# A change to a kernel

A Trainium2 kernel in raw Bass. Each change is traced through the code before it is run; then its result is given, and at the end why.

## The inputs

From the reference program:

~~~python
kernel_name = 'mk_adj_preln_d2_adj_r2_13f6dd'
~~~

The reference program's inputs, by name, type and shape:

~~~text
x: float32 [2048, 512]
adj: float32 [2048, 2048]
L0_gnn_adj_scaling_factor: float32 []
L0_gnn_weight: float32 [512, 512]
L0_gnn_wgt_alpha: float32 []
L0_gnn_act_alpha: float32 []
L0_gnn_act_alpha2: float32 []
~~~

## The kernel

This version passes the check below.

~~~python
import numpy as np
import concourse.bass as bass
from concourse import mybir
from contextlib import ExitStack
P = 128
N = 2048
D = 512
T = N // P
KD = D // P
W = N // 2
B = W // P
UNITS = 2 * T
PAIR = 2 * N
ACT_LEVELS = 2 ** 4 - 1
WGT_LEVELS = 2 ** 3 - 1
SA = 256.0
SG = 256.0
SZ = 32.0
GROUPS = (0, 4, 10, T)
MAGIC = 1.5 * 2.0 ** 23
EPS = 1e-5
SPILL = 7
def gnn_kernel(nc, x, adj, adj_scale, weight, wgt_alpha, act_alpha, act_alpha2, out):
    f32, f16 = mybir.dt.float32, mybir.dt.float16
    ALU, ACT = mybir.AluOpType, mybir.ActivationFunctionType
    ds = bass.ds
    ctx = ExitStack()
    with ctx:
        def sb(name, cols, dt=f32):
            return ctx.enter_context(nc.sbuf_tensor(name, [P, cols], dt))
        def pb(name, cols, dt=f32):
            return ctx.enter_context(nc.psum_tensor(name, [P, cols], dt))
        def sem(name):
            return ctx.enter_context(nc.semaphore(name))
        z_dram = nc.dram_tensor("z_spill", [T - SPILL, P, 2 * D], f16, kind="Internal").ap()
        at = sb("at", T * PAIR, f16)
        feat = sb("feat", T * D)
        featp = feat[:, :].bitcast(f16)
        small = sb("small", T * D, f16)
        a_in = sb("a_in", 4 * W)
        split = sb("split", 2 * 2 * W, f16)
        tmp = sb("tmp", 2 * D)
        tmpp = tmp[:, :].bitcast(f16)
        ident = sb("ident", P, f16)
        mean_of = sb("mean_of", P)
        scal = sb("scal", 4)
        rec = sb("rec", 4)
        cst = sb("cst", 8)
        c_act, c_sup, c_out, c_wgt = cst[:, 0:1], cst[:, 1:2], cst[:, 2:3], cst[:, 3:4]
        pos_magic, neg_magic = cst[:, 4:5], cst[:, 5:6]
        st = sb("st", 4 * 6)
        mv = sb("mv", T * 2)
        mv3 = mv[:, :].rearrange("p (t two) -> p t two", two=2)
        agg = sb("agg", 2)
        pause = sb("pause", 1)
        mean = sb("mean", T)
        var = sb("var", 2 * T)
        inv = sb("inv", 2 * T)
        nt1 = sb("nt1", 2 * T)
        nt2 = sb("nt2", 2 * T)
        rowsum = sb("rowsum", UNITS)
        mask = sb("mask", T)
        rd = sb("rd", T)
        cz = sb("cz", T)
        wstat = sb("wstat", 4)
        neg_mean = wstat[:, 2:3]
        def late(tile, off, cols, dt):
            v = at[:, tile * PAIR + off:tile * PAIR + off + cols * (2 if dt == f32 else 1)]
            return v.bitcast(f32) if dt == f32 else v
        acc = late(15, 0, N, f32)
        w_raw = late(14, 0, KD * D, f32)
        w_int = late(13, 0, KD * D, f16)
        hq = [late(13, 2048 + 1024 * k, 2 * D, f16) for k in range(2)]
        xq = [late(12, 2048 * k, 2 * D, f32) for k in range(2)]
        sq = [late(11, 2048 * k, 2 * D, f32) for k in range(2)]
        hT = [late(10, 1024 * k, 2 * D, f16) for k in range(2)]
        ps_t = [pb(f"ps_t{k}", W, f16) for k in range(2)]
        ps_u = pb("ps_u", 2 * D)
        ps_uh = ps_u[:, :].bitcast(f16)
        ps_p = pb("ps_p", 2 * D)
        ps_m = pb("ps_m", D)
        def t_bank(q, part):
            return ps_t[part][:, :] if q % 2 == 0 else ps_uh[:, part * W:(part + 1) * W]
        def sup_banks(m):
            return ps_u if m % 2 == 0 else ps_p
        scal_in = sem("scal_in")
        w_in = sem("w_in")
        x_in = [sem(f"x_in{n}") for n in range(T // 2)]
        a_arr = [sem(f"a_arr{k}") for k in range(4)]
        x1_stored = sem("x1_stored")
        z_stored = [sem("z_stored0"), sem("z_stored1")]
        z_back = [sem(f"z_back{k}") for k in range(T - SPILL)]
        x1_back = [sem("x1_back0"), sem("x1_back1")]
        out_stored = [sem("out_stored0"), sem("out_stored1")]
        consts = sem("consts")
        chain = sem("chain")
        cst_ready = sem("cst_ready")
        var_ready = sem("var_ready")
        sd_ready = sem("sd_ready")
        wst_ready = sem("wst_ready")
        neg_mean_ready = sem("neg_mean_ready")
        wst_ps = sem("wst_ps")
        w_ready = sem("w_ready")
        xq_ready = sem("xq_ready")
        hq_ready = sem("hq_ready")
        hT_ps = sem("hT_ps")
        hT_ready = sem("hT_ready")
        sup_ps = sem("sup_ps")
        sup_out = sem("sup_out")
        sup_clamped = sem("sup_clamped")
        sq_ready = sem("sq_ready")
        hi_ready = sem("hi_ready")
        lo_ready = sem("lo_ready")
        thi_ps = sem("thi_ps")
        tlo_ps = sem("tlo_ps")
        athi = sem("athi")
        atlo = sem("atlo")
        acc_done = sem("acc_done")
        col_ps = sem("col_ps")
        prod_done = sem("prod_done")
        prod_free = sem("prod_free")
        gt_ready = sem("gt_ready")
        ghi = sem("ghi")
        g_ready = sem("g_ready")
        sum_ready = sem("sum_ready")
        shi = sem("shi")
        slo = sem("slo")
        half_used = sem("half_used")
        zhi = sem("zhi")
        y_done = sem("y_done")
        block = ctx.enter_context(nc.Block())
        adj_cols = adj.rearrange("(j p) c -> p j c", p=P)
        x_tiles = x.rearrange("(t p) d -> p t d", p=P)
        out_tiles = out.rearrange("(t p) d -> p t d", p=P)
        feat3 = feat[:, :].rearrange("p (t d) -> p t d", d=D)
        def unit_in(k):
            return a_in[:, k * W:(k + 1) * W]
        def part(k, lo):
            return split[:, (2 * k + lo) * W:(2 * k + lo + 1) * W]
        def at_half(r, lo, h):
            return at[:, ds(r * PAIR + lo * N + h * W, W)]
        def at_block(r, lo, j):
            return at[:, ds(r * PAIR + lo * N + j * P, P)]
        def g_part(t, lo):
            return featp[:, ds(t * 2 * D + lo * D, D)]
        def z_part(j, lo):
            if j < SPILL:
                return small[:, (2 * j + lo) * D:(2 * j + lo + 1) * D]
            return g_part(j - SPILL, lo)
        @block.sync
        def _(sp):
            def load_x(n):
                sp.dma_start(feat3[:, 2 * n:2 * n + 2, :], x_tiles[:, 2 * n:2 * n + 2, :]).then_inc(x_in[n], 16)
            load_x(0)
            sp.dma_start(w_raw.rearrange("p (k d) -> p k d", d=D),
                         weight.rearrange("(k p) d -> p k d", p=P)).then_inc(w_in, 16)
            load_x(1)
            for n, v in enumerate((adj_scale, wgt_alpha, act_alpha, act_alpha2)):
                sp.dma_start(scal[:, n:n + 1], v.partition_broadcast(P)).then_inc(scal_in, 16)
            for n in range(2, T // 2):
                load_x(n)
            def rows(lot, k):
                sp.dma_start(unit_in(k), adj[ds((2 * lot + k // 2) * P, P), (k % 2) * W:(k % 2 + 1) * W])\
                  .then_inc(a_arr[k], 16)
            for k in range(4):
                rows(0, k)
            with sp.Fori(1, UNITS // 4) as lot:
                for k in range(4):
                    sp.wait_ge(hi_ready, 4 * lot + k - 3)
                    sp.wait_ge(lo_ready, 4 * lot + k - 3)
                    sp.wait_ge(acc_done, 4 * lot + k - 3)
                    rows(lot, k)
            def store_x1(n, t, k):
                sp.wait_ge(prod_free, 2 + t + k)
                if not (isinstance(n, int) and n == 0):
                    sp.wait_ge(x1_stored, 16 * n)
                sp.dma_start(out_tiles[:, ds(t, k), :], feat3[:, ds(t, k), :]).then_inc(x1_stored, 16)
            store_x1(0, 0, 4)
            store_x1(1, 4, 4)
            def columns(lot, k):
                sp.dma_start(unit_in(k).rearrange("p (j c) -> p j c", c=P),
                             adj_cols[:, (k % 2) * B:(k % 2 + 1) * B, ds((2 * lot + k // 2) * P, P)])\
                  .then_inc(a_arr[k], 16)
            for k in range(4):
                sp.wait_ge(hi_ready, UNITS - 3 + k)
                sp.wait_ge(lo_ready, UNITS - 3 + k)
                sp.wait_ge(acc_done, UNITS - 3 + k)
                columns(0, k)
            with sp.Fori(0, 4) as k:
                store_x1(k + 2, 2 * k + 8, 2)
            def spill(m, n):
                sp.wait_ge(prod_free, 18 + m + 1)
                sp.dma_start(z_dram[ds(m - SPILL, 1), :, :].rearrange("a p d -> p (a d)"),
                             tmpp[:, n * 2 * D:(n + 1) * 2 * D]).then_inc(z_stored[n], 16)
            def sum_lot(c, last, spills):
                for k in range(4):
                    if not last:
                        sp.wait_ge(slo, 4 * c + k + 1)
                        columns(c + 1, k)
                    if spills and k == 1:
                        spill(2 * c - 1, 1)
                if spills:
                    spill(2 * c, 0)
            with sp.Fori(0, 4) as c:
                sum_lot(c, False, False)
            with sp.Fori(4, 7) as c:
                sum_lot(c, False, True)
            sum_lot(7, True, True)
            spill(T - 1, 1)
            for k in range(T - SPILL):
                m = SPILL + k
                sp.wait_ge(half_used, UNITS - 1 if k < B else UNITS)
                sp.wait_ge(z_stored[m % 2], 16 * ((m - SPILL) // 2 + 1))
                sp.dma_start(featp[:, k * 2 * D:(k + 1) * 2 * D], z_dram[k]).then_inc(z_back[k], 16)
            def load_x1(t, n):
                sp.dma_start(a_in[:, n * D:(n + 1) * D], out[ds(t * P, P), :]).then_inc(x1_back[n], 16)
            def store_out(t, n):
                sp.wait_ge(prod_free, 34 + t + 1)
                sp.dma_start(out[ds(t * P, P), :], a_in[:, (2 + n) * D:(3 + n) * D]).then_inc(out_stored[n], 16)
            sp.wait_ge(slo, UNITS)
            sp.wait_ge(x1_stored, 16 * 6)
            for n in range(2):
                load_x1(n, n)
            with sp.Fori(0, T // 2 - 1) as c:
                for n in range(2):
                    store_out(2 * c + n, n)
                    load_x1(2 * c + n + 2, n)
            for n in range(2):
                store_out(T - 2 + n, n)
            for n in range(2):
                sp.wait_ge(out_stored[n], 16 * (T // 2))
        @block.gpsimd
        def _(pool):
            nc.gpsimd.memset(mean_of[:, :], 1.0 / P).then_inc(consts, 1)
            nc.gpsimd.memset(ident[:, :], 0.0).then_inc(consts, 1)
            pool.wait_ge(consts, 2)
            nc.gpsimd.affine_select(out=ident[:, :], in_=ident[:, :], compare_op=ALU.not_equal, fill=1.0,
                                    base=0, pattern=[[-1, P]], channel_multiplier=1).then_inc(consts, 1)
            def accumulate(lot, k, first):
                half = acc[:, (k % 2) * W:(k % 2 + 1) * W]
                pool.wait_ge(a_arr[k], 16 * (lot + 1))
                if first and k < 2:
                    nc.gpsimd.tensor_copy(half, unit_in(k)).then_inc(acc_done, 1)
                else:
                    pool.wait_ge(acc_done, 4 * lot + k - 1)
                    nc.gpsimd.tensor_tensor(half, half, unit_in(k), ALU.add).then_inc(acc_done, 1)
            for n in range(T // 2):
                pool.wait_ge(sup_out, n + 1)
                nc.gpsimd.tensor_scalar(sq[n % 2], sq[n % 2], MAGIC + ACT_LEVELS, MAGIC,
                                        ALU.min, ALU.max).then_inc(sup_clamped, 1)
                pool.wait_ge(sup_clamped, n + 1)
                nc.gpsimd.tensor_scalar(small[:, 2 * n * D:2 * (n + 1) * D], sq[n % 2], -MAGIC, 1.0,
                                        ALU.add, ALU.mult).then_inc(sq_ready, 1)
                if 2 <= n < 6:
                    accumulate(0, n - 2, True)
            with pool.Fori(1, UNITS // 4) as lot:
                for k in range(4):
                    accumulate(lot, k, False)
        @block.scalar
        def _(act):
            def root(n, a, b):
                act.wait_ge(var_ready, n)
                nc.scalar.activation(nt1[:, a:b] if isinstance(a, int) else nt1[:, ds(a, b)],
                                     var[:, a:b] if isinstance(a, int) else var[:, ds(a, b)],
                                     ACT.Sqrt).then_inc(sd_ready, 1)
            act.wait_ge(w_in, 16)
            nc.scalar.activation(w_int, w_raw, ACT.Copy, accum_out=wstat[:, 0:1]).then_inc(wst_ready, 1)
            act.wait_ge(wst_ps, 1)
            nc.scalar.activation(neg_mean, ps_m[:, 0:1], ACT.Copy, scale=-1.0 / (KD * D)).then_inc(neg_mean_ready, 1)
            act.wait_ge(neg_mean_ready, 1)
            nc.scalar.activation(w_int, w_raw, ACT.Square, bias=neg_mean,
                                 accum_out=wstat[:, 1:2]).then_inc(wst_ready, 1)
            root(1, GROUPS[0], GROUPS[1])
            root(2, T, T + 1)
            root(3, GROUPS[1], GROUPS[2])
            def hi_rows(u, q, lot):
                act.wait_ge(a_arr[q % 4], 16 * (lot + 1))
                if not (isinstance(u, int) and u < 2):
                    act.wait_ge(thi_ps, u - 1)
                    act.wait_ge(lo_ready, u - 1)
                nc.scalar.activation(part(q % 2, 0), unit_in(q % 4), ACT.Copy, scale=SA,
                                     accum_out=rowsum[:, ds(u, 1)]).then_inc(hi_ready, 1)
            def hi_columns(u, r, q):
                act.wait_ge(thi_ps, u + 1)
                nc.scalar.activation(at_half(r, 0, q % 2), t_bank(q, 0), ACT.Copy).then_inc(athi, 1)
            for n in range(T // 2 + 2):
                if n < T // 2:
                    if n == 3:
                        root(4, GROUPS[2], GROUPS[3])
                    act.wait_ge(xq_ready, n + 1)
                    if n >= 2:
                        act.wait_ge(hT_ps, n - 1)
                    nc.scalar.activation(hq[n % 2], xq[n % 2], ACT.Relu, bias=neg_magic).then_inc(hq_ready, 1)
                if 1 <= n <= T // 2:
                    m = n - 1
                    act.wait_ge(hT_ps, m + 1)
                    if m >= 2:
                        act.wait_ge(sup_ps, m - 1)
                    nc.scalar.activation(hT[m % 2], ps_t[m % 2][:, :], ACT.Copy).then_inc(hT_ready, 1)
                if n in (5, 6):
                    hi_rows(n - 5, n - 5, 0)
                if n >= 2:
                    m = n - 2
                    act.wait_ge(sup_ps, m + 1)
                    if m >= 2:
                        act.wait_ge(sq_ready, m - 1)
                    nc.scalar.activation(sq[m % 2], sup_banks(m)[:, :], ACT.Identity,
                                         bias=pos_magic, scale=c_sup).then_inc(sup_out, 1)
                if n == T // 2:
                    hi_columns(0, 0, 0)
            with act.Fori(0, (UNITS - 4) // 4) as b:
                for q in range(4):
                    u = 4 * b + q + 2
                    hi_rows(u, q + 2, b + (q + 2) // 4)
                    hi_columns(u - 1, 2 * b + (q + 1) // 2, q + 1)
            for u in (UNITS - 2, UNITS - 1):
                hi_rows(u, u % 4, u // 4)
                if u == UNITS - 1:
                    act.wait_ge(col_ps, 1)
                hi_columns(u - 1, (u - 1) // 2, u - 1)
            hi_columns(UNITS - 1, T - 1, 1)
            root(5, 0, T + 8)
            def g_hi(first, stored, tiles):
                act.wait_ge(x1_stored, stored)
                for n in range(tiles):
                    act.wait_ge(gt_ready, first + n + 1)
                    nc.scalar.activation(g_part(first + n, 0), tmp[:, (n % 2) * D:(n % 2 + 1) * D],
                                         ACT.Relu).then_inc(ghi, 1)
            def sum_hi(c, k):
                v = 4 * c + k
                act.wait_ge(sum_ready, v + 1)
                if not (isinstance(c, int) and v < 2):
                    act.wait_ge(half_used, v - 1)
                nc.scalar.activation(part(k % 2, 0), unit_in(k), ACT.Copy).then_inc(shi, 1)
            g_hi(0, 16, 4)
            root(6, T + 8, T + 10)
            with act.Fori(1, 3) as k:
                g_hi(4 * k, 32 * k, 4)
                root(6 + k, 2 * k + T + 8, 2)
            sum_hi(0, 0)
            sum_hi(0, 1)
            g_hi(12, 80, 2)
            root(9, T + 14, T + 16)
            g_hi(14, 96, 2)
            def z_hi(m, k, spilled):
                act.wait_ge(half_used, 2 * m + 2)
                if spilled == 2:
                    act.wait_ge(z_stored[k], 8 * (m - SPILL - 1 + k))
                dst = tmpp[:, k * 2 * D:k * 2 * D + D] if spilled else small[:, ds(m * 2 * D, D)]
                nc.scalar.activation(dst, ps_p[:, k * D:(k + 1) * D], ACT.Copy,
                                     scale=cz[:, ds(m, 1)]).then_inc(zhi, 1)
            def act_sums(c, first, spilled):
                if not first:
                    sum_hi(c, 0)
                    sum_hi(c, 1)
                    z_hi(2 * c - 1, 1, spilled)
                sum_hi(c, 2)
                sum_hi(c, 3)
                z_hi(2 * c, 0, spilled)
            act_sums(0, True, 0)
            with act.Fori(1, 4) as c:
                act_sums(c, False, 0)
            act_sums(4, False, 1)
            with act.Fori(5, T // 2) as c:
                act_sums(c, False, 2)
            z_hi(T - 1, 1, 2)
        @block.vector
        def _(dve):
            count = [0]
            def link(ins):
                count[0] += 1
                ins.then_inc(chain, 1)
                dve.wait_ge(chain, count[0])
            def link_at(base, ins):
                ins.then_inc(chain, 1)
                dve.wait_ge(chain, base + 1)
                return base + 1
            def newton(n, a, w, base, extra=None):
                s = (lambda t: t[:, ds(a, w)])
                dve.wait_ge(sd_ready, n)
                base = link_at(base, nc.vector.reciprocal(s(inv), s(nt1)))
                base = link_at(base, nc.vector.tensor_tensor(s(nt2), s(inv), s(inv), ALU.mult))
                base = link_at(base, nc.vector.tensor_tensor(s(nt2), s(nt2), s(var), ALU.mult))
                base = link_at(base, nc.vector.tensor_scalar(s(nt2), s(nt2), -0.5, 1.5, ALU.mult, ALU.add))
                return link_at(base, nc.vector.tensor_tensor(s(inv), s(inv), s(nt2), ALU.mult))
            link(nc.vector.memset(pos_magic, MAGIC))
            nc.vector.memset(neg_magic, -MAGIC).then_inc(prod_free, 2)
            def row_stats(n):
                dve.wait_ge(x_in[n], 16)
                for t in (2 * n, 2 * n + 1):
                    last = nc.vector.bn_stats(st[:, 6 * (t % 4):6 * (t % 4) + 6], feat[:, t * D:(t + 1) * D])
                link(last)
                for t in (2 * n, 2 * n + 1):
                    last = nc.vector.bn_aggr(mv[:, 2 * t:2 * t + 2], st[:, 6 * (t % 4):6 * (t % 4) + 6])
                link(last)
            def group_var(a, b):
                nc.vector.tensor_scalar(var[:, a:b], mv3[:, a:b, 1], EPS, None, ALU.add).then_inc(var_ready, 1)
            def group_scale(n, a, b):
                count[0] = newton(n, a, b - a, count[0])
                link(nc.vector.tensor_scalar(rd[:, a:b], inv[:, a:b], c_act, None, ALU.mult))
            def quantise(n):
                if n >= 2:
                    dve.wait_ge(hq_ready, n - 1)
                for k in range(2):
                    t = 2 * n + k
                    last = nc.vector.tensor_scalar(xq[n % 2][:, k * D:(k + 1) * D], feat[:, t * D:(t + 1) * D],
                                                   mv[:, 2 * t:2 * t + 1], rd[:, t:t + 1],
                                                   ALU.subtract, ALU.mult)
                link(last)
                nc.vector.tensor_scalar(xq[n % 2], xq[n % 2], float(ACT_LEVELS), MAGIC, ALU.min, ALU.add)\
                  .then_inc(xq_ready, 1)
            row_stats(0)
            row_stats(1)
            group_var(GROUPS[0], GROUPS[1])
            dve.wait_ge(scal_in, 64)
            link(nc.vector.reciprocal(rec[:, :], scal[:, :]))
            nc.vector.tensor_scalar(c_act, rec[:, 2:3], float(ACT_LEVELS), None, ALU.mult)
            link(nc.vector.tensor_scalar(c_sup, scal[:, 2:3], scal[:, 1:2], 1.0 / WGT_LEVELS, ALU.mult, ALU.mult))
            nc.vector.tensor_scalar(c_sup, c_sup, rec[:, 3:4], None, ALU.mult)
            link(nc.vector.tensor_scalar(c_out, rec[:, 0:1], scal[:, 0:1], scal[:, 3:4], ALU.mult, ALU.mult))
            link(nc.vector.tensor_scalar(c_out, c_out, 1.0 / (ACT_LEVELS * SA), None, ALU.mult))
            row_stats(2)
            dve.wait_ge(wst_ps, 2)
            nc.vector.tensor_scalar(var[:, T:T + 1], ps_m[:, 1:2], float(P) / float(D * D - 1), None, ALU.mult)\
              .then_inc(var_ready, 1)
            group_scale(1, GROUPS[0], GROUPS[1])
            quantise(0)
            quantise(1)
            dve.wait_ge(var_ready, 2)
            count[0] = newton(2, T, 1, count[0])
            link(nc.vector.tensor_scalar(c_wgt, inv[:, T:T + 1], rec[:, 1:2], float(WGT_LEVELS), ALU.mult, ALU.mult))
            link(nc.vector.tensor_scalar(w_raw, w_raw, neg_mean, c_wgt, ALU.add, ALU.mult))
            link(nc.vector.tensor_scalar(w_raw, w_raw, float(WGT_LEVELS), -float(WGT_LEVELS), ALU.min, ALU.max))
            nc.vector.tensor_scalar(w_int, w_raw, MAGIC, MAGIC, ALU.add, ALU.subtract).then_inc(w_ready, 1)
            row_stats(3)
            row_stats(4)
            group_var(GROUPS[1], GROUPS[2])
            row_stats(5)
            group_scale(3, GROUPS[1], GROUPS[2])
            quantise(2)
            row_stats(6)
            quantise(3)
            row_stats(7)
            group_var(GROUPS[2], GROUPS[3])
            quantise(4)
            group_scale(4, GROUPS[2], GROUPS[3])
            for n in range(5, T // 2):
                quantise(n)
            def lo_rows(u, q):
                dve.wait_ge(hi_ready, u + 1)
                if not (isinstance(u, int) and u < 2):
                    dve.wait_ge(tlo_ps, u - 1)
                nc.vector.scalar_tensor_tensor(part(q % 2, 1), unit_in(q % 4), SA, part(q % 2, 0),
                                               ALU.mult, ALU.subtract).then_inc(lo_ready, 1)
            def lo_columns(u, r, q):
                dve.wait_ge(tlo_ps, u + 1)
                nc.vector.tensor_copy(at_half(r, 1, q % 2), t_bank(q, 1)).then_inc(atlo, 1)
            def x1_tile(r, bank, base):
                dve.wait_ge(prod_done, r + 1)
                xr = feat[:, ds(r * D, D)]
                nc.vector.scalar_tensor_tensor(xr, bank, c_out, xr, ALU.mult, ALU.add).then_inc(prod_free, 1)
                dve.wait_ge(prod_free, r + 3)
                nc.vector.memset(pause[:, :], 0.0)
                base = link_at(base, nc.vector.bn_stats(st[:, 0:6], xr))
                nc.vector.memset(pause[:, :], 0.0)
                base = link_at(base, nc.vector.bn_aggr(agg[:, :], st[:, 0:6]))
                nc.vector.tensor_copy(mean[:, ds(r, 1)], agg[:, 0:1])
                return link_at(base, nc.vector.tensor_scalar(var[:, ds(T + r, 1)], agg[:, 1:2], EPS, None, ALU.add))
            PER_TILE = 3
            def dve_rows(b, base):
                for q in range(4):
                    u = 4 * b + q + 2
                    lo_rows(u, q + 2)
                    lo_columns(u - 1, 2 * b + (q + 1) // 2, q + 1)
                    if q == 1 and not isinstance(b, int):
                        x1_tile(b - 1, ps_p[:, ds(((b - 1) % 2) * D, D)], base)
            lo_rows(0, 0)
            lo_rows(1, 1)
            lo_columns(0, 0, 0)
            dve_rows(0, None)
            base = count[0]
            with dve.Fori(1, (UNITS - 4) // 4) as b:
                dve_rows(b, base + PER_TILE * (b - 1))
            count[0] = base + PER_TILE * ((UNITS - 4) // 4 - 1)
            for u in (UNITS - 2, UNITS - 1):
                lo_rows(u, u)
                if u == UNITS - 1:
                    dve.wait_ge(col_ps, 1)
                lo_columns(u - 1, (u - 1) // 2, u - 1)
                if u == UNITS - 2:
                    count[0] = x1_tile(T // 2 - 2, ps_p[:, 0:D], count[0])
            lo_columns(UNITS - 1, T - 1, 1)
            rs3 = rowsum[:, :].rearrange("p (t two) -> p t two", two=2)
            link(nc.vector.tensor_tensor(nt2[:, 0:T], rs3[:, :, 0], rs3[:, :, 1], ALU.add))
            link(nc.vector.tensor_scalar(nt2[:, 0:T], nt2[:, 0:T], 0.5 / SA, 1.0, ALU.mult, ALU.add))
            link(nc.vector.scalar_tensor_tensor(nt2[:, 0:T], ps_m[:, 8:8 + T], 0.5 * P, nt2[:, 0:T],
                                                ALU.mult, ALU.add))
            link(nc.vector.tensor_scalar(mask[:, :], nt2[:, 0:T], 0.0, None, ALU.is_gt))
            link(nc.vector.tensor_scalar(var[:, 0:T], nt2[:, 0:T], 1e-30, None, ALU.max))
            count[0] = x1_tile(T // 2 - 1, ps_p[:, D:2 * D], count[0])
            nc.vector.memset(pause[:, :], 0.0).then_inc(var_ready, 1)
            count[0] = newton(5, 0, T + 8, count[0])
            link(nc.vector.tensor_tensor(inv[:, 0:T], inv[:, 0:T], mask[:, :], ALU.mult))
            link(nc.vector.tensor_scalar(cz[:, :], inv[:, 0:T], 0.5 * SZ / (SA * SG), None, ALU.mult))
            link(nc.vector.scalar_tensor_tensor(rd[:, 0:8], inv[:, T:T + 8], SG, inv[:, 0:8], ALU.mult, ALU.mult))
            def g_tiles(first, tiles):
                for a in range(0, tiles, 2):
                    for n in range(2):
                        t = first + a + n
                        if not (isinstance(first, int) and t < 2):
                            dve.wait_ge(g_ready, t - 1)
                        nc.vector.tensor_scalar(tmp[:, n * D:(n + 1) * D], feat[:, ds(t * D, D)],
                                                mean[:, ds(t, 1)], rd[:, ds(t, 1)],
                                                ALU.subtract, ALU.mult).then_inc(gt_ready, 1)
                    for n in range(2):
                        t = first + a + n
                        dve.wait_ge(ghi, t + 1)
                        nc.vector.scalar_tensor_tensor(g_part(t, 1), tmp[:, n * D:(n + 1) * D], 0.0, g_part(t, 0),
                                                       ALU.max, ALU.subtract).then_inc(g_ready, 1)
            def x1_pair(k, base):
                r = 2 * k + 8
                for n in range(2):
                    base = x1_tile(r + n, ps_p[:, n * D:(n + 1) * D], base)
                nc.vector.memset(pause[:, :], 0.0).then_inc(var_ready, 1)
                base = newton(6 + k, T + r, 2, base)
                return link_at(base, nc.vector.scalar_tensor_tensor(
                    rd[:, ds(r, 2)], inv[:, ds(T + r, 2)], SG, inv[:, ds(r, 2)], ALU.mult, ALU.mult))
            PER_PAIR = 12
            def sum_unit(c, k, diag_half, base):
                i, h = 2 * c + k // 2, k % 2
                u = unit_in(k)
                dve.wait_ge(a_arr[k], 16 * (UNITS // 4 + c + 1))
                dve.wait_ge(athi, UNITS)
                base = link_at(base, nc.vector.scalar_tensor_tensor(u, u, SA, at_half(i, 0, h), ALU.mult, ALU.add))
                last = nc.vector.tensor_tensor(u, u, at_half(i, 1, h), ALU.add)
                if h == diag_half:
                    base = link_at(base, last)
                    diag = a_in[:, ds(k * W + (i - B * h) * P, P)]
                    last = nc.vector.scalar_tensor_tensor(diag, ident[:, :], 2 * SA, diag, ALU.mult, ALU.add)
                last.then_inc(sum_ready, 1)
                return base
            def sum_lo(c, k):
                dve.wait_ge(shi, 4 * c + k + 1)
                nc.vector.tensor_tensor(part(k % 2, 1), unit_in(k), part(k % 2, 0), ALU.subtract).then_inc(slo, 1)
            g_tiles(0, 4)
            base = x1_pair(0, count[0])
            assert base == count[0] + PER_PAIR
            with dve.Fori(1, 3) as k:
                g_tiles(4 * k, 4)
                x1_pair(k, base + PER_PAIR * (k - 1))
            base = base + 2 * PER_PAIR
            dve.wait_ge(consts, 3)
            base = sum_unit(0, 0, 0, base)
            base = sum_unit(0, 1, 0, base)
            sum_lo(0, 0)
            sum_lo(0, 1)
            g_tiles(12, 2)
            base = x1_pair(3, base)
            g_tiles(14, 2)
            def z_lo(m, k, spilled):
                dve.wait_ge(zhi, m + 1)
                if spilled:
                    hi, lo = tmpp[:, k * 2 * D:k * 2 * D + D], tmpp[:, k * 2 * D + D:(k + 1) * 2 * D]
                else:
                    hi, lo = small[:, ds(m * 2 * D, D)], small[:, ds(m * 2 * D + D, D)]
                nc.vector.scalar_tensor_tensor(lo, ps_p[:, k * D:(k + 1) * D], cz[:, ds(m, 1)], hi,
                                               ALU.mult, ALU.subtract).then_inc(prod_free, 1)
            def dve_sums(c, first, spilled, diag_half, base):
                if not first:
                    base = sum_unit(c, 0, diag_half, base)
                    base = sum_unit(c, 1, diag_half, base)
                    sum_lo(c, 0)
                base = sum_unit(c, 2, diag_half, base)
                if not first:
                    sum_lo(c, 1)
                    z_lo(2 * c - 1, 1, spilled)
                base = sum_unit(c, 3, diag_half, base)
                sum_lo(c, 2)
                sum_lo(c, 3)
                z_lo(2 * c, 0, spilled)
                return base
            PER_LOT = 6
            base = dve_sums(0, True, False, 0, base)
            with dve.Fori(1, 4) as c:
                dve_sums(c, False, False, 0, base + PER_LOT * (c - 1))
            base = base + 3 * PER_LOT
            with dve.Fori(4, T // 2) as c:
                dve_sums(c, False, True, 1, base + PER_LOT * (c - 4))
            z_lo(T - 1, 1, True)
            def out_tile(c, n):
                t = 2 * c + n
                dve.wait_ge(y_done, t + 1)
                dve.wait_ge(x1_back[n], 16 * (c + 1))
                if not (isinstance(c, int) and c == 0):
                    dve.wait_ge(out_stored[n], 16 * c)
                nc.vector.scalar_tensor_tensor(a_in[:, (2 + n) * D:(3 + n) * D], ps_p[:, n * D:(n + 1) * D],
                                               1.0 / (SA * SZ), a_in[:, n * D:(n + 1) * D],
                                               ALU.mult, ALU.add).then_inc(prod_free, 1)
            for n in range(2):
                out_tile(0, n)
            with dve.Fori(1, T // 2) as c:
                for n in range(2):
                    out_tile(c, n)
        @block.tensor
        def _(pe):
            pe.wait_ge(consts, 3)
            for n in range(2):
                pe.wait_ge(wst_ready, n + 1)
                nc.tensor.matmul(ps_m[:, n:n + 1], mean_of[:, :], wstat[:, n:n + 1], start=True, stop=True)\
                  .then_inc(wst_ps, 1)
            def support(m):
                pe.wait_ge(hT_ready, m + 1)
                if m >= 2:
                    pe.wait_ge(sup_out, m - 1)
                ps = sup_banks(m)
                for t in range(2):
                    for k in range(KD):
                        last = nc.tensor.matmul(ps[:, t * D:(t + 1) * D],
                                                hT[m % 2][:, (t * KD + k) * P:(t * KD + k + 1) * P],
                                                w_int[:, k * D:(k + 1) * D], start=(k == 0), stop=(k == KD - 1))
                last.then_inc(sup_ps, 1)
            for n in range(T // 2):
                pe.wait_ge(hq_ready, n + 1)
                if n >= 2:
                    pe.wait_ge(hT_ready, n - 1)
                for k in range(2 * KD):
                    last = nc.tensor.transpose(ps_t[n % 2][:, k * P:(k + 1) * P], hq[n % 2][:, k * P:(k + 1) * P],
                                               ident[:, :])
                last.then_inc(hT_ps, 1)
                if n == 0:
                    pe.wait_ge(w_ready, 1)
                else:
                    support(n - 1)
            def turn(u, q):
                for lo, ready, freed, done in ((0, hi_ready, athi, thi_ps), (1, lo_ready, atlo, tlo_ps)):
                    pe.wait_ge(ready, u + 1)
                    if not (isinstance(u, int) and u < 2):
                        pe.wait_ge(freed, u - 1)
                    for k in range(B):
                        last = nc.tensor.transpose(t_bank(q, lo)[:, k * P:(k + 1) * P],
                                                   part(q % 2, lo)[:, k * P:(k + 1) * P], ident[:, :])
                    last.then_inc(done, 1)
            pe.wait_ge(hT_ready, T // 2)
            turn(0, 0)
            support(T // 2 - 1)
            pe.wait_ge(sup_out, T // 2 - 1)
            turn(1, 1)
            pe.wait_ge(sup_out, T // 2)
            pe.wait_ge(sq_ready, T // 2)
            def layer0(r, bank, js):
                if js[0] == 0:
                    pe.wait_ge(prod_free, r + 1)
                    pe.wait_ge(athi, 2 * r + 2)
                    pe.wait_ge(atlo, 2 * r + 2)
                for j in js:
                    for lo in range(2):
                        last = nc.tensor.matmul(bank, at_block(r, lo, j),
                                                small[:, j * D:(j + 1) * D],
                                                start=(j == 0 and lo == 0), stop=(j == T - 1 and lo == 1))
                if js[-1] == T - 1:
                    last.then_inc(prod_done, 1)
            with pe.Fori(0, (UNITS - 4) // 4) as b:
                for q in range(4):
                    turn(4 * b + q + 2, q)
                    layer0(b, ps_p[:, ds((b % 2) * D, D)], list(range(4 * q, 4 * q + 4)))
            turn(UNITS - 2, 0)
            layer0(T // 2 - 1, ps_p[:, D:2 * D], list(range(0, 8)))
            turn(UNITS - 1, 1)
            pe.wait_ge(acc_done, UNITS)
            for j in range(T):
                last = nc.tensor.matmul(ps_m[:, 8 + j:9 + j], acc[:, j * P:(j + 1) * P], mean_of[:, 0:1],
                                        start=True, stop=True)
            last.then_inc(col_ps, 1)
            layer0(T // 2 - 1, ps_p[:, D:2 * D], list(range(8, T)))
            with pe.Fori(T // 4, T // 2) as c:
                for k in range(2):
                    layer0(2 * c + k, ps_p[:, k * D:(k + 1) * D], list(range(T)))
            def second(c, k, first):
                v, i, n = 4 * c + k, 2 * c + k // 2, k // 2
                if k % 2 == 0:
                    pe.wait_ge(prod_free, T + 1 + i)
                pe.wait_ge(slo, v + 1)
                for b in range(B):
                    j = (k % 2) * B + b
                    if first:
                        pe.wait_ge(g_ready, j + 1)
                    for lo, g_lo in ((0, 0), (0, 1), (1, 0)):
                        last = nc.tensor.matmul(ps_p[:, n * D:(n + 1) * D], part(k % 2, lo)[:, b * P:(b + 1) * P],
                                                g_part(j, g_lo), start=(j == 0 and lo + g_lo == 0),
                                                stop=(j == T - 1 and lo == 1))
                last.then_inc(half_used, 1)
            for k in range(4):
                second(0, k, k < 2)
            with pe.Fori(1, T // 2) as c:
                for k in range(4):
                    second(c, k, False)
            def third(c, n, first):
                i = 2 * c + n
                pe.wait_ge(prod_free, 2 * T + 1 + i)
                for j in range(T):
                    if first and j >= SPILL:
                        pe.wait_ge(z_back[j - SPILL], 16)
                    for lo, z_lo in ((0, 0), (0, 1), (1, 0)):
                        last = nc.tensor.matmul(ps_p[:, n * D:(n + 1) * D], at_block(i, lo, j), z_part(j, z_lo),
                                                start=(j == 0 and lo + z_lo == 0), stop=(j == T - 1 and lo == 1))
                last.then_inc(y_done, 1)
            third(0, 0, True)
            third(0, 1, False)
            with pe.Fori(1, T // 2) as c:
                for n in range(2):
                    third(c, n, False)
_INS = ["x", "adj", "L0_gnn_adj_scaling_factor", "L0_gnn_weight", "L0_gnn_wgt_alpha", "L0_gnn_act_alpha",
        "L0_gnn_act_alpha2"]
def kernel(**inputs):
    import concourse.bacc as bacc
    from concourse.bass_utils import run_bass_kernel_spmd
    nc = bacc.Bacc("TRN2", target_bir_lowering=False, num_devices=1)
    arrays, args = {}, []
    for name in _INS:
        a = np.ascontiguousarray(inputs[name])
        if a.ndim == 0:
            a = a.reshape(1)
        arrays[f"in_{name}"] = a
        args.append(nc.dram_tensor(f"in_{name}", a.shape, mybir.dt.from_np(a.dtype), kind="ExternalInput").ap())
    args.append(nc.dram_tensor("out_0", (N, D), mybir.dt.float32, kind="ExternalOutput").ap())
    gnn_kernel(nc, *args)
    r = run_bass_kernel_spmd(nc, [arrays], core_ids=[0])
    return r.results[0]["out_0"]
~~~

## The check

Each version is built for the chip and then run in the instruction-level simulator with its race detector on. The run must end, and the outputs must be finite and agree with the reference within bounds. A version can fail by a data race, a semaphore race, a deadlock, NaN or inf, wrong values, a read of memory that it has not written, or a refusal by the build. The simulator fills memory that was never written with NaN and refuses most reads of bytes that still belong to an earlier tile. The race detector takes semaphore waits and drains, with what follows from them, as order. Queue order serves between TensorE's matmuls and transposes, except in the row-tile case below; on another engine it does not order a compute instruction's write after an earlier compute instruction's read, whatever the distance. It also counts as data races, when nothing orders them, two engines on one PSUM bank and 32-partition quadrant, reads included; two matmuls from different row tiles of one tiling mode into one bank and quadrant; and two Pool instructions in which different Q7 cores both read or both write the same 16 partitions, the cores being counted from each operand's start partition. A wait on an engine's compute instruction covers its earlier compute instructions. Most reads of SBUF or PSUM bytes last written under another tensor's name are refused, padding included.

## Change 1, to the kernel above

~~~diff
--- before.py
+++ after.py
@@ -47,7 +47,7 @@
         rec = sb("rec", 4)
         cst = sb("cst", 8)
         c_act, c_sup, c_out, c_wgt = cst[:, 0:1], cst[:, 1:2], cst[:, 2:3], cst[:, 3:4]
-        pos_magic, neg_magic = cst[:, 4:5], cst[:, 5:6]
+        pos_magic, neg_magic, b_wgt = cst[:, 4:5], cst[:, 5:6], cst[:, 6:7]
         st = sb("st", 4 * 6)
         mv = sb("mv", T * 2)
         mv3 = mv[:, :].rearrange("p (t two) -> p t two", two=2)
@@ -61,6 +61,7 @@
         rowsum = sb("rowsum", UNITS)
         mask = sb("mask", T)
         rd = sb("rd", T)
+        shift = sb("shift", T)
         cz = sb("cz", T)
         wstat = sb("wstat", 4)
         neg_mean = wstat[:, 2:3]
@@ -100,7 +101,12 @@
         wst_ready = sem("wst_ready")
         neg_mean_ready = sem("neg_mean_ready")
         wst_ps = sem("wst_ps")
+        w_scaled = sem("w_scaled")
+        w_clipped = sem("w_clipped")
         w_ready = sem("w_ready")
+        c_wgt_ready = sem("c_wgt_ready")
+        shift_ready = sem("shift_ready")
+        xn_ready = sem("xn_ready")
         xq_ready = sem("xq_ready")
         hq_ready = sem("hq_ready")
         hT_ps = sem("hT_ps")
@@ -240,14 +246,15 @@
                 half = acc[:, (k % 2) * W:(k % 2 + 1) * W]
                 pool.wait_ge(a_arr[k], 16 * (lot + 1))
                 if first and k < 2:
-                    nc.gpsimd.tensor_copy(half, unit_in(k)).then_inc(acc_done, 1)
+                    nc.gpsimd.tensor_scalar(half, unit_in(k), 0.0, 1.0, ALU.add, ALU.mult).then_inc(acc_done, 1)
                 else:
                     pool.wait_ge(acc_done, 4 * lot + k - 1)
                     nc.gpsimd.tensor_tensor(half, half, unit_in(k), ALU.add).then_inc(acc_done, 1)
+            pool.wait_ge(w_clipped, 1)
+            nc.gpsimd.tensor_scalar(w_raw, w_raw, MAGIC, 1.0, ALU.add, ALU.mult).then_inc(w_ready, 1)
+            pool.wait_ge(w_ready, 1)
+            nc.gpsimd.tensor_scalar(w_int, w_raw, -MAGIC, 1.0, ALU.add, ALU.mult).then_inc(w_ready, 1)
             for n in range(T // 2):
-                pool.wait_ge(sup_out, n + 1)
-                nc.gpsimd.tensor_scalar(sq[n % 2], sq[n % 2], MAGIC + ACT_LEVELS, MAGIC,
-                                        ALU.min, ALU.max).then_inc(sup_clamped, 1)
                 pool.wait_ge(sup_clamped, n + 1)
                 nc.gpsimd.tensor_scalar(small[:, 2 * n * D:2 * (n + 1) * D], sq[n % 2], -MAGIC, 1.0,
                                         ALU.add, ALU.mult).then_inc(sq_ready, 1)
@@ -272,7 +279,6 @@
                                  accum_out=wstat[:, 1:2]).then_inc(wst_ready, 1)
             root(1, GROUPS[0], GROUPS[1])
             root(2, T, T + 1)
-            root(3, GROUPS[1], GROUPS[2])
             def hi_rows(u, q, lot):
                 act.wait_ge(a_arr[q % 4], 16 * (lot + 1))
                 if not (isinstance(u, int) and u < 2):
@@ -283,6 +289,19 @@
             def hi_columns(u, r, q):
                 act.wait_ge(thi_ps, u + 1)
                 nc.scalar.activation(at_half(r, 0, q % 2), t_bank(q, 0), ACT.Copy).then_inc(athi, 1)
+            def normalise(n):
+                if n == 0 or 2 * n in GROUPS:
+                    act.wait_ge(shift_ready, 1 + GROUPS.index(2 * n))
+                if n >= 2:
+                    act.wait_ge(hq_ready, n - 1)
+                nc.scalar.activation(xq[n % 2][:, 0:D], feat[:, 2 * n * D:(2 * n + 1) * D], ACT.Identity,
+                                     bias=shift[:, 2 * n:2 * n + 1],
+                                     scale=rd[:, 2 * n:2 * n + 1]).then_inc(xn_ready, 1)
+            normalise(0)
+            act.wait_ge(c_wgt_ready, 1)
+            nc.scalar.activation(w_raw, w_raw, ACT.Identity, bias=b_wgt, scale=c_wgt).then_inc(w_scaled, 1)
+            root(3, GROUPS[1], GROUPS[2])
+            normalise(1)
             for n in range(T // 2 + 2):
                 if n < T // 2:
                     if n == 3:
@@ -291,14 +310,16 @@
                     if n >= 2:
                         act.wait_ge(hT_ps, n - 1)
                     nc.scalar.activation(hq[n % 2], xq[n % 2], ACT.Relu, bias=neg_magic).then_inc(hq_ready, 1)
+                    if n + 2 < T // 2:
+                        normalise(n + 2)
                 if 1 <= n <= T // 2:
                     m = n - 1
                     act.wait_ge(hT_ps, m + 1)
                     if m >= 2:
                         act.wait_ge(sup_ps, m - 1)
                     nc.scalar.activation(hT[m % 2], ps_t[m % 2][:, :], ACT.Copy).then_inc(hT_ready, 1)
-                if n in (5, 6):
-                    hi_rows(n - 5, n - 5, 0)
+                if n in (6, 7):
+                    hi_rows(n - 6, n - 6, 0)
                 if n >= 2:
                     m = n - 2
                     act.wait_ge(sup_ps, m + 1)
@@ -334,11 +355,11 @@
                 nc.scalar.activation(part(k % 2, 0), unit_in(k), ACT.Copy).then_inc(shi, 1)
             g_hi(0, 16, 4)
             root(6, T + 8, T + 10)
+            sum_hi(0, 0)
+            sum_hi(0, 1)
             with act.Fori(1, 3) as k:
                 g_hi(4 * k, 32 * k, 4)
                 root(6 + k, 2 * k + T + 8, 2)
-            sum_hi(0, 0)
-            sum_hi(0, 1)
             g_hi(12, 80, 2)
             root(9, T + 14, T + 16)
             g_hi(14, 96, 2)
@@ -398,17 +419,21 @@
             def group_scale(n, a, b):
                 count[0] = newton(n, a, b - a, count[0])
                 link(nc.vector.tensor_scalar(rd[:, a:b], inv[:, a:b], c_act, None, ALU.mult))
+                nc.vector.scalar_tensor_tensor(shift[:, a:b], mv3[:, a:b, 0], -1.0, rd[:, a:b],
+                                               ALU.mult, ALU.mult).then_inc(shift_ready, 1)
             def quantise(n):
                 if n >= 2:
                     dve.wait_ge(hq_ready, n - 1)
-                for k in range(2):
-                    t = 2 * n + k
-                    last = nc.vector.tensor_scalar(xq[n % 2][:, k * D:(k + 1) * D], feat[:, t * D:(t + 1) * D],
-                                                   mv[:, 2 * t:2 * t + 1], rd[:, t:t + 1],
-                                                   ALU.subtract, ALU.mult)
-                link(last)
+                t = 2 * n + 1
+                link(nc.vector.tensor_scalar(xq[n % 2][:, D:2 * D], feat[:, t * D:(t + 1) * D],
+                                             mv[:, 2 * t:2 * t + 1], rd[:, t:t + 1], ALU.subtract, ALU.mult))
+                dve.wait_ge(xn_ready, n + 1)
                 nc.vector.tensor_scalar(xq[n % 2], xq[n % 2], float(ACT_LEVELS), MAGIC, ALU.min, ALU.add)\
                   .then_inc(xq_ready, 1)
+            def clip_support(m):
+                dve.wait_ge(sup_out, m + 1)
+                nc.vector.tensor_scalar(sq[m % 2], sq[m % 2], MAGIC, MAGIC + ACT_LEVELS, ALU.max, ALU.min)\
+                  .then_inc(sup_clamped, 1)
             row_stats(0)
             row_stats(1)
             group_var(GROUPS[0], GROUPS[1])
@@ -424,17 +449,18 @@
             nc.vector.tensor_scalar(var[:, T:T + 1], ps_m[:, 1:2], float(P) / float(D * D - 1), None, ALU.mult)\
               .then_inc(var_ready, 1)
             group_scale(1, GROUPS[0], GROUPS[1])
-            quantise(0)
-            quantise(1)
             dve.wait_ge(var_ready, 2)
             count[0] = newton(2, T, 1, count[0])
             link(nc.vector.tensor_scalar(c_wgt, inv[:, T:T + 1], rec[:, 1:2], float(WGT_LEVELS), ALU.mult, ALU.mult))
-            link(nc.vector.tensor_scalar(w_raw, w_raw, neg_mean, c_wgt, ALU.add, ALU.mult))
-            link(nc.vector.tensor_scalar(w_raw, w_raw, float(WGT_LEVELS), -float(WGT_LEVELS), ALU.min, ALU.max))
-            nc.vector.tensor_scalar(w_int, w_raw, MAGIC, MAGIC, ALU.add, ALU.subtract).then_inc(w_ready, 1)
+            nc.vector.tensor_scalar(b_wgt, neg_mean, c_wgt, None, ALU.mult).then_inc(c_wgt_ready, 1)
+            quantise(0)
             row_stats(3)
             row_stats(4)
             group_var(GROUPS[1], GROUPS[2])
+            dve.wait_ge(w_scaled, 1)
+            nc.vector.tensor_scalar(w_raw, w_raw, float(WGT_LEVELS), -float(WGT_LEVELS),
+                                    ALU.min, ALU.max).then_inc(w_clipped, 1)
+            quantise(1)
             row_stats(5)
             group_scale(3, GROUPS[1], GROUPS[2])
             quantise(2)
@@ -442,10 +468,15 @@
             quantise(3)
             row_stats(7)
             group_var(GROUPS[2], GROUPS[3])
+            clip_support(0)
             quantise(4)
             group_scale(4, GROUPS[2], GROUPS[3])
+            clip_support(1)
             for n in range(5, T // 2):
                 quantise(n)
+                clip_support(n - 3)
+            clip_support(T // 2 - 3)
+            clip_support(T // 2 - 2)
             def lo_rows(u, q):
                 dve.wait_ge(hi_ready, u + 1)
                 if not (isinstance(u, int) and u < 2):
@@ -477,6 +508,7 @@
             lo_rows(0, 0)
             lo_rows(1, 1)
             lo_columns(0, 0, 0)
+            clip_support(T // 2 - 1)
             dve_rows(0, None)
             base = count[0]
             with dve.Fori(1, (UNITS - 4) // 4) as b:
@@ -545,15 +577,15 @@
             g_tiles(0, 4)
             base = x1_pair(0, count[0])
             assert base == count[0] + PER_PAIR
-            with dve.Fori(1, 3) as k:
-                g_tiles(4 * k, 4)
-                x1_pair(k, base + PER_PAIR * (k - 1))
-            base = base + 2 * PER_PAIR
             dve.wait_ge(consts, 3)
             base = sum_unit(0, 0, 0, base)
             base = sum_unit(0, 1, 0, base)
             sum_lo(0, 0)
             sum_lo(0, 1)
+            with dve.Fori(1, 3) as k:
+                g_tiles(4 * k, 4)
+                x1_pair(k, base + PER_PAIR * (k - 1))
+            base = base + 2 * PER_PAIR
             g_tiles(12, 2)
             base = x1_pair(3, base)
             g_tiles(14, 2)
@@ -628,7 +660,7 @@
                                                ident[:, :])
                 last.then_inc(hT_ps, 1)
                 if n == 0:
-                    pe.wait_ge(w_ready, 1)
+                    pe.wait_ge(w_ready, 2)
                 else:
                     support(n - 1)
             def turn(u, q):
~~~

### Trace

1. The diff in order:
 - `b_wgt` is `cst` column 6; `shift` is a new SBUF tensor, [P, 16] fp32.
 - New semaphores: `w_scaled`, `w_clipped`, `c_wgt_ready`, `shift_ready`, `xn_ready`.
 - Pool: the first copy into `acc` becomes a `tensor_scalar`; Pool rounds the weight in two steps (`w_ready` reaches 2); it drops the clamp of `sq`.
 - ACT: `root(3)` moves; `normalise(n)` writes half 0 of `xq`; ACT scales `w_raw`; `hi_rows(0/1)` move to trips 6 and 7; `sum_hi(0,0..1)` move before the `Fori(1, 3)`.
 - DVE: `group_scale` writes `shift`; `quantise` does only half 1, then clips both; `clip_support` is new; the weight work is reordered; `sum_unit`/`sum_lo` move before the loop.
 - PE waits `w_ready` 2.

2. Space and legality. `at` 131072, `feat` 32768, `small` 16384, `a_in` 16384, `split` 8192, `tmp` 4096, `ident` 256, `mean_of` 512: 209664 bytes. The small tensors were 1212 bytes and become 1276, so the total is 210940. The limit is about 208 KiB, about 212,800; padding each tiny tensor to 32 bytes adds about 100. It fits. Pool's new operands are all SBUF. The [P,1] scale and bias of the ACT work are fp32 SBUF pointers, which the ScalarE page of the Trainium skill allows.

3. Weight path. Does ACT overwrite `w_raw` while its own Square still reads it? ACT waits `c_wgt_ready` 1. DVE raises it after `dve.wait_ge(wst_ps, 2)`, PE raises that after `wst_ready` 2, and Square raises that one. Ordered. `b_wgt` reads `neg_mean`, covered by the same chain, and `c_wgt`, which is linked. DVE clips after `w_scaled` 1, Pool adds MAGIC after `w_clipped` 1, waits `w_ready` 1, then writes `w_int`. ACT's early junk writes to `w_int` precede through the same chain. PE waits for 2 before `support(0)`. The fp32 store between the two Pool steps performs the rounding, and the result is an integer in -7..7. The algebra `raw*c + mean_neg*c` equals the old form up to fp32 rounding.

4. `shift`. It is written after the linked `rd`; `mv` is linked too. `group_scale` runs three times, so `shift_ready` is 1, 2, 3. `normalise` waits at n=0 for 1, at n=2 (2n=4, index 1) for 2, at n=5 (2n=10, index 2) for 3. n=1, 3, 4 use tiles 2, 6, 8, inside groups already awaited; n=6, 7 likewise. The `feat` bytes come from DMAs whose `x_in` DVE waited on before.

5. Is `xq` overwritten under a reader? `normalise(2)` writes half 0 of `xq[0]`, last read by ACT's Relu(0); it waits `hq_ready` 1, which Relu(0) raises. DVE's in-place clip was earlier, under `xq_ready`. On DVE, `quantise(2)` waits `hq_ready` 1 before half 1, links, waits `xn_ready` 3, then clips both halves. At n=7 the waits are `hq_ready` 6 and `xn_ready` 8; `normalise(7)` is issued on trip 5. Every byte is written before the clip.

6. `sq`. ACT writes `sq[m%2]`, raising `sup_out` m+1; DVE clips, raising `sup_clamped`; Pool reads, raising `sq_ready`. ACT's next write of that slot at m waits `sq_ready` m-1, Pool's read of m-2, which follows the clip. Clips issued: 0, 1, then 2, 3, 4 in the loop, then 5, 6, then 7: eight in order. The clamp bounds are unchanged.

7. Can the interleaving deadlock, first trips? DVE `quantise(0)` needs `xn_ready` 1, which ACT gives after `shift_ready` 1. ACT then needs `c_wgt_ready`, issued before `quantise(0)`. `group_var` raises `var_ready` 3 before DVE waits for `w_scaled`, and ACT gives `w_scaled` before `root(3)`. `quantise(1)` needs `normalise(1)`, behind `root(3)` with `var_ready` 3: present. `group_scale(3)` needs `sd_ready` 3: present. `quantise(2)` and `quantise(3)` need Relu 0 and 1 and `normalise(2)`, `(3)`, satisfied by `shift_ready` 2.

8. Middle trips. `clip_support(0)` needs `sup_out` 1 from ACT trip 2: that needs `xq_ready` 3, `hT_ps` 2 and `sup_ps` 1. PE gives it with `w_ready` 2 and `hT_ready` 1. `group_scale(4)` needs `root(4)`, first on ACT trip 3, with `var_ready` 4 already raised. ACT's `normalise(5)` on that trip waits `shift_ready` 3, and DVE issues that before `clip_support(1)`, which is the wait on `sup_out` 2. No cycle. `clip_support(2)` needs ACT trip 4 with `xq_ready` 5, raised by `quantise(4)`, and `sq_ready` 1 from Pool after clip 0. Clips 3 and 4 use `xq_ready` 6 and 7 likewise.

9. Last trips. `clip_support(6)` stands before `lo_rows(0, 0)`, while PE's `turn(0, 0)` needs `lo_ready` 1. `sup_out` 7 needs only `sup_ps` 7, given by `support(6)` inside the PE loop before that turn, and `sq_ready` 5. ACT raises it before `hi_columns(0, 0, 0)`. `clip_support(7)` needs `sup_ps` 8, after `turn(0, 0)`, which needs `lo_rows(0)`, issued before the clip. ACT's `hi_columns(0)` needs `thi_ps` 1, free by then. `turn(1, 1)` waits `sup_out` 7, then `hi_ready` and `lo_ready` 2. All progress, and `sq_ready` 8 opens the layer.

10. Later overwriting of scratch in `at`: tiles 11 to 14 are written by columns only after PE turns that follow `sq_ready` 8, `w_ready` 2 and the supports. Pool's reads of `w_raw` and `sq`, and DVE's clips, precede those.

11. Moved sums. `a_arr[0]` must reach 144: eight row loads plus one column load. SP's earlier stores need `prod_free` 6 and 10, and tiles 0..7 give 2+8=10. Column loads need only hi, lo and `acc_done` up to 32. `sum_hi(0,0)` overwrites `part(0,0)`; the PE read is closed by ACT's `thi_ps` 32, the DVE read by `sum_ready`. `sum_lo` is closed by `tlo_ps` 32. ACT order `root(6)`, sums, `g_hi(4)` matches DVE order `x1_pair(0)`, sums, `g_tiles(4)`. `x1_stored` 32 and 64 come from stores after tiles 0..7 and 8..11; SP's store loop does not depend on the sums beyond DVE order.

12. Chain counts. The two `sum_unit` calls return base+2 and base+3; the loop starts from that base with 12 per pair, then adds 24. Values match increments in the new issue order.

13. The Pool `tensor_scalar` with +0.0 and *1.0 preserves the fp32 adjacency values. Each new semaphore has one issuing engine, with increments in order.

14. The riskiest new access is `normalise` writing half of `xq` beside DVE; `act.wait_ge(hq_ready, n - 1)` and `dve.wait_ge(xn_ready, n + 1)` close it. The tightest ordering, `normalise(5)` against `clip_support(1)`, also holds. The remaining doubt is rare quantisation flips from changed fp32 rounding. The forecast is a pass.

Verdict before the run: it passes the check (chance of passing: 90 in 100).

### Result

The version passed the check.

## Why change 1 passed

A near version deadlocked:

~~~text
DeadlockException: Deadlock detected!
simulate(): machine quiescent with 36 timeline(s) still parked — deadlock:
  core 0 I-2114: parked on SemWait { wait: SyncWait { sync_type: semaphore, id: 145, ant_name: Some("hq_ready"), wait_mode: sem_ge_imm, wait_value: Some(1), wait_reg: None }, receive_overhead_ns: 29 }
  core 0 I-392: parked on SemWait { wait: SyncWait { sync_type: semaphore, id: 139, ant_name: Some("w_clipped"), wait_mode: sem_ge_imm, wait_value: Some(1), wait_reg: None }, receive_overhead_ns: 35 }
[cut]
~~~

From that version to this one:

~~~diff
--- before.py
+++ after.py
@@ -280,6 +280,4 @@
             root(1, GROUPS[0], GROUPS[1])
             root(2, T, T + 1)
-            act.wait_ge(c_wgt_ready, 1)
-            nc.scalar.activation(w_raw, w_raw, ACT.Identity, bias=b_wgt, scale=c_wgt).then_inc(w_scaled, 1)
             def hi_rows(u, q, lot):
                 act.wait_ge(a_arr[q % 4], 16 * (lot + 1))
@@ -301,9 +299,11 @@
                                      scale=rd[:, 2 * n:2 * n + 1]).then_inc(xn_ready, 1)
             normalise(0)
+            act.wait_ge(c_wgt_ready, 1)
+            nc.scalar.activation(w_raw, w_raw, ACT.Identity, bias=b_wgt, scale=c_wgt).then_inc(w_scaled, 1)
             root(3, GROUPS[1], GROUPS[2])
             normalise(1)
             for n in range(T // 2 + 2):
                 if n < T // 2:
-                    if n == 2:
+                    if n == 3:
                         root(4, GROUPS[2], GROUPS[3])
                     act.wait_ge(xq_ready, n + 1)
@@ -450,9 +450,9 @@
               .then_inc(var_ready, 1)
             group_scale(1, GROUPS[0], GROUPS[1])
-            quantise(0)
             dve.wait_ge(var_ready, 2)
             count[0] = newton(2, T, 1, count[0])
             link(nc.vector.tensor_scalar(c_wgt, inv[:, T:T + 1], rec[:, 1:2], float(WGT_LEVELS), ALU.mult, ALU.mult))
             nc.vector.tensor_scalar(b_wgt, neg_mean, c_wgt, None, ALU.mult).then_inc(c_wgt_ready, 1)
+            quantise(0)
             row_stats(3)
             row_stats(4)
@@ -476,6 +476,6 @@
                 quantise(n)
                 clip_support(n - 3)
-            for m in range(5, T // 2):
-                clip_support(m)
+            clip_support(T // 2 - 3)
+            clip_support(T // 2 - 2)
             def lo_rows(u, q):
                 dve.wait_ge(hi_ready, u + 1)
@@ -509,4 +509,5 @@
             lo_rows(1, 1)
             lo_columns(0, 0, 0)
+            clip_support(T // 2 - 1)
             dve_rows(0, None)
             base = count[0]
~~~

The easiest place to break is the start-up exchange between ACT and DVE. The rule comes from the code: each engine issues its block in order, so a wait holds back every increment behind it.

In the near version ACT stood at `act.wait_ge(c_wgt_ready, 1)` before `normalise(0)`. DVE stood in `quantise(0)` at `dve.wait_ge(xn_ready, n + 1)`, before the `b_wgt` instruction that raises `c_wgt_ready`. The increment that each engine waited for lay behind the wait at which the other engine stood. The printed parks fit: `hq_ready` never reached 1, so PE likely waits for the first Relu, and `w_clipped` never reached 1, so Pool waits for the weight. The message's cut part may hold the ACT and DVE pair; it is not printed.

Here `normalise(0)` precedes the ACT wait and needs only `shift_ready` 1, while `c_wgt_ready` is raised before `quantise(0)`. By the code either move alone breaks this cycle (not run).

The near version had a second cycle, not reached: `clip_support(7)` stood before `lo_rows(0, 0)`. It needs `sup_out` 8, hence `support(T // 2 - 1)`, which PE issues after `turn(0, 0)`, which needs `lo_ready` 1. Now it follows `lo_columns(0, 0, 0)`. `root(4)` at `n == 2` would not have blocked: `var_ready` 4 needs only ACT's trips 0 and 1.

On a chip. No chip run of this version is shown, and a pass in the simulator leaves that open.

The trace in hindsight. The forecast was right. Step 7 decided it: it names `xn_ready` 1 from `normalise(0)` after `shift_ready` 1, and `c_wgt_ready` issued before `quantise(0)`, exactly the order the near version lacked. Step 9 closed the second cycle by placing `lo_rows(0)` ahead of the last clip. Recounted: 210940 bytes, `shift_ready` 1 to 3, `sq_ready` 5 for `sup_out` 7, `a_arr[0]` at 144, and base+2 then base+3 all hold. The pass settles the doubt in step 14 about quantisation flips for the checked inputs and bounds.

To carry over. When work of one chain is split between two in-order engines, list both engines' waits and increments in issue order, and check that no increment the other engine needs stands behind a wait that can only be met after the other engine gets past its own, at the first trip and at the hand-over to the next phase.
